# A change to a kernel

A Trainium2 kernel in raw Bass. Each change is traced through the code before it is run; then its result is given, and at the end why.

## The inputs

From the reference program:

~~~python
kernel_name = 'mk_decoder_postln_d1_seqx_r2_d645f7'
~~~

The reference program's inputs, by name, type and shape:

~~~text
x: float32 [32, 100, 512]
ctx_1024: float32 [32, 722, 512]
L0_attn_Wq: float32 [512, 512]
L0_attn_Wk: float32 [512, 512]
L0_attn_Wv: float32 [512, 512]
L0_attn_Wo: float32 [512, 512]
L0_attn_bo: float32 [512]
L0_attn_w: float32 [16]
L0_attn_v: float32 [16]
L0_xattn_Wq: float32 [512, 512]
L0_xattn_bq: float32 [512]
L0_xattn_Wk: float32 [512, 512]
L0_xattn_bk: float32 [512]
L0_xattn_Wv: float32 [512, 512]
L0_xattn_bv: float32 [512]
L0_xattn_Wo: float32 [512, 512]
L0_xattn_bo: float32 [512]
L0_ffn_w_gate: int32 [1536, 512]
L0_ffn_w_up: int32 [1536, 512]
L0_ffn_w_down: int32 [512, 1536]
~~~

## The kernel

This version passes the check below. Parts that the changes do not touch are left out, as marked.

~~~python
from contextlib import ExitStack
import concourse.bass as bass
from concourse import mybir
B, T, S, D, H = 32, 100, 722, 512, 16
HD = D // H
F = 1536
P = 128
KD = D // P
KF = F // P
N = B * T
GT = 640
NG = N // GT
TT = GT // P
HALF = GT // 2
HALF_P = P // 2
QUADS = H // 4
QT = 4 * T
# ... lines 18 to 29 left out
def wait(eng, sem, value):
    if isinstance(value, int) and value <= 0:
        return
    eng.wait_ge(sem, value)
def wait_apart(eng, sem, value, passed):
    wait(eng, sem, value)
    eng.sem_inc(passed, 1)
def later(g):
    return not isinstance(g, int) or g > 0
def col(base, width):
    return slice(base, base + width) if isinstance(base, int) else bass.ds(base, width)
def products(pe, out, terms, chunks, lhs, rhs):
    last = None
    for k in range(chunks):
        for n, (a, b) in enumerate(terms):
            last = pe.matmul(out, lhs(a, k), rhs(b, k),
# ... lines 46 to 59 left out
def wrap_high(act, target, sem_high, done, sem_wrapped):
    act.wait_ge(sem_high, done)
    for k in range(KD):
        act.activation(target[0][:, k, :, P:], target[0][:, k, :, 0:HALF_P].bitcast(F32), ACT.Copy).then_inc(sem_wrapped, 1)
def wrap_low(dve, target, sem_low, done, sem_wrapped):
    dve.wait_ge(sem_low, done)
    for k in range(KD):
        dve.tensor_copy(target[1][:, k, :, P:], target[1][:, k, :, 0:HALF_P].bitcast(F32)).then_inc(sem_wrapped, 1)
def split_weights(raws, targets, staging, sem_loaded, sem_high, sem_low, present=0):
# ... lines 69 to 71 left out
    def load(sp, which=every):
        for n in which:
            wait(sp, sem_high, KD * (n - 1))
            wait(sp, sem_low, KD * (n - 1))
            sp.dma_start(staging[n % 2], raws[n]).then_inc(sem_loaded[n % 2], 16)
    def chunk(tile, k):
        return tile[:, k, :] if len(tile.shape) == 3 else tile[:, k, :, 0:P]
    def raw(n, k):
        rows = staging[n % 2][:, k, :]
        return rows if len(targets[n][0].shape) == 3 else rows.rearrange("p (m c) -> p m c", c=P)
    def high(act, which=every, chunks=range(KD)):
        for n in which:
            for k in chunks:
                wait(act, sem_loaded[n % 2], loaded(n))
                act.activation(chunk(targets[n][0], k), raw(n, k), ACT.Copy).then_inc(sem_high, 1)
    def low(dve, which=every, chunks=range(KD)):
        for n in which:
            for k in chunks:
                wait(dve, sem_high, KD * n + k + 1)
                wait(dve, sem_loaded[n % 2], loaded(n))
# ... lines 92 to 98 stand in the diff
    UNITS = 2 * HALVES + TT
    TOTAL = NG * UNITS
    BEFORE = 11
    V_RING = 3
    V_UNIT = (8, 9, 18, 19, 20)
    HH = H // 2
# ... lines 105 to 107 left out
    with ExitStack() as ctx, ExitStack() as of_attention, ExitStack() as of_units, ExitStack() as of_outputs:
        def sb(name, shape, dt=F32):
            return of_attention.enter_context(nc.sbuf_tensor("A_" + name, shape, dt))
        def right(held, name, shape, dt=F32):
            return held.enter_context(nc.sbuf_tensor(name, shape, dt, side="right"))
# ... lines 113 to 116 left out
        def psum(name):
            return ctx.enter_context(nc.psum_tensor("A_" + name, [P, 512], F32))
        staging = [right(ctx, f"wstage{i}", [P, KD, D]) for i in range(2)]
        ident = cross_w("ident", [P, P], F32)
        minus_half = cross_w("minus_half", [P, 1], F32)
        W = [Split(unit_sb, n, [P, KD, D]) for n in ("wq", "wk", "wv")]
# ... lines 123 to 131 left out
        qs = [sb(f"q{i}", [P, QUADS, T]) for i in range(2)]
        ks = [sb(f"k{i}", [P, QUADS, T]) for i in range(2)]
# ... lines 134 to 136 left out
        pT = [sb(f"pT{i}", [T, 4, T]) for i in range(2)]
        neg_max = sb("neg_max", [T, 2, H])
        rowsum, inv = sb("rowsum", [T, 2, HH]), sb("inv", [T, 2, HH])
        oo = [sb(f"o{i}", [P, QUADS, T]) for i in range(2)]
        ps_s = ctx.enter_context(nc.psum_tensor("A_ps_s", [P, 4, 512], F32))
        ps_t, ps_o = psum("ps_t"), psum("ps_o")
# ... lines 143 to 149 left out
        next_loaded, consts = sem("A_next_loaded"), sem("A_consts")
# ... lines 151 to 156 left out
        s_done, rel_done, max_done, sub_done = (sem("A_" + n) for n in ("s_done", "rel_done", "max_done", "sub_done"))
        exp_done, sum_done, inv_done, norm_done = (sem("A_" + n) for n in ("exp_done", "sum_done", "inv_done", "norm_done"))
        t_done, pT_done, pv_done, o_done = (sem("A_" + n) for n in ("t_done", "pT_done", "pv_done", "o_done"))
# ... lines 160 to 168 left out
        def slot(s, i):
            first, last = units_before(s), units_before(s + 1)
# ... lines 171 to 191 left out
        cross = [WrappedSplit(cross_w, "cross_wk"), Split(cross_w, "cross_wv", [P, KD, D])]
        ps_y, ps_tx = ps_a, [ps_s[:, 0, :], ps_s[:, 1, :]]
        ps_q = [ps_s[:, 2, :], ps_s[:, 3, :], ps_t[:, :], ps_o[:, :]]
        b_loaded = sem("C_b_loaded")
# ... lines 196 to 198 left out
        o_high, o_low = sem("C_o_high"), sem("C_o_low")
        xb_loaded, xb_done = sem("C_x_loaded"), sem("C_xb_done")
        y_done, r_done, stat_done, mv_done, eps_done = (sem("C_" + n) for n in
                                                        ("y_done", "r_done", "stat_done", "mv_done", "eps_done"))
# ... lines 203 to 209 stand in the diff
        with nc.Block() as block:
            c_load, c_high, c_low = split_weights([r.rearrange("(k p) n -> p k n", p=P) for r in raws], norm_w + cross,
                                                  [t[:, :, :] for t in staging], w_loaded_c, w_high_c, w_low_c, present=2)
            @block.sync
            def _(sp):
                x_cols = xT.rearrange("(k p) t -> p k t", p=P)
                tiled = [d.rearrange("(m p) t -> p m t", p=P) for d in (q_d, k_d, o_d)]
                def load_x(g):
# ... lines 218 to 220 left out
                    sp.dma_start(xraw[:, :, :], x_cols[:, :, col(g * GT, GT)]).then_inc(x_loaded, 16)
                def store_unit(u):
                    g, r = divmod(u, UNITS)
                    if r in V_UNIT:
                        n = TT * g + V_UNIT.index(r)
                        sp.wait_ge(unit_out, u + 1)
                        sp.dma_start(v_d[col(n * P, P), :], v_out[n % V_RING][:, :]).then_inc(v_stored[n % V_RING], 16)
# ... lines 228 to 233 left out
                def load_qk(b):
                    g, r = divmod(b * T + T - 1, GT)
                    wait(sp, s_done, b - 1)
                    for which, dst in ((0, qs), (1, ks)):
                        sp.wait_ge(qk_stored[which][r // HALF], 16 * (g + 1))
                        sp.dma_start(dst[b % 2][:, :, :], tiled[which][:, :, col(b * T, T)]).then_inc(qk_loaded[b % 2], 16)
                def load_v(b):
                    n = (b * T + T - 1) // P
                    wait(sp, pv_done, QUADS * (b - 2))
                    sp.wait_ge(v_stored[n % V_RING], 16 * (n // V_RING + 1))
                    sp.dma_start(vs[b % 3][:, :], v_d[col(b * T, T), :]).then_inc(v_loaded[b % 3], 16)
                def store_o(b):
                    sp.wait_ge(o_done, b + 1)
                    sp.dma_start(tiled[2][:, :, col(b * T, T)], oo[b % 2][:, :, :]).then_inc(o_stored[b % 2], 16)
# ... lines 248 to 259 left out
                def store_q(g):
                    for m in range(KD):
                        sp.wait_ge(qf_done, QU * g + 2 * (m + 1))
                        sp.dma_start(cq_d.rearrange("(m p) t -> p m t", p=P)[:, m, col(g * GT, GT)],
                                     qo[:, m, :]).then_inc(q_stored, 16)
# ... lines 265 to 362 left out
                def normalise(b, half):
                    pool.wait_ge(inv_done, 2 * b + half + 1)
                    part = e[b % 2][:, HH * half:HH * (half + 1), :]
                    pool.tensor_tensor(part, part, inv[:, half, :].unsqueeze(2).broadcast_to([T, HH, T]), ALU.mult)\
                        .then_inc(norm_done, 1)
# ... lines 368 to 435 left out
                def exps(b, half):
                    act.wait_ge(sub_done, 2 * b + half + 1)
                    wait(act, t_done, QUADS * (b - 1))
                    part = slice(HH * half, HH * (half + 1))
                    act.activation(e[b % 2][:, part, :], s_rel[b % 2][:, part, :], ACT.Exp).then_inc(exp_done, 1)
# ... lines 441 to 446 left out
                def take_result(b):
                    act.wait_ge(pv_done, QUADS * (b + 1))
                    wait(act, o_stored[b % 2], 16 * (b // 2))
                    act.activation(oo[b % 2][:, :, :], ps_o[:, 0:QT].rearrange("p (m t) -> p m t", m=QUADS),
                                   ACT.Copy).then_inc(o_done, 1)
# ... lines 452 to 573 left out
                def normalise(n):
                    dve.wait_ge(rstd_done, n + 1)
                    if n >= TT and n % TT == 0:
                        dve.wait_ge(x1_stored, 16 * (n // TT))
                    dve.tensor_scalar(x1[:, n % TT, :], r[n % 2][:, :], mv[n % 2][:, 0:1], rstd[n % 2][:, 0:1],
                                      ALU.subtract, ALU.mult).then_inc(x1_done, 1)
# ... lines 580 to 665 left out
            def _(pe):
# ... lines 667 to 688 left out
                def scores(b):
                    pe.wait_ge(qk_loaded[b % 2], 32 * (b // 2 + 1))
                    wait(pe, rel_done, b)
                    for m in range(QUADS):
                        for j in range(4):
                            r = slice(HD * j, HD * (j + 1))
                            last = pe.matmul(ps_s[0:T, j, m * T:(m + 1) * T], qs[b % 2][r, m, :], ks[b % 2][r, m, :],
                                             start=True, stop=True, tile_position=(HD * j, 0))
                    last.then_inc(s_done, 1)
                def transposes(b, bank):
                    pe.wait_ge(norm_done, 2 * b + bank // 2 + 1)
                    wait(pe, pT_done, QUADS * b + bank)
                    for m in range(4):
                        last = pe.transpose(ps_t[0:T, m * T:(m + 1) * T], e[b % 2][:, 4 * bank + m, :], ident[0:T, 0:T])
                    last.then_inc(t_done, 1)
                def weighted_sum(b, bank):
                    if bank == 0:
                        pe.wait_ge(v_loaded[b % 3], 16 * (b // 3 + 1))
                        wait(pe, o_done, b)
                    pe.wait_ge(pT_done, QUADS * b + bank + 1)
                    for m in range(4):
                        c = (4 * m + bank) * HD
                        last = pe.matmul(ps_o[HD * m:HD * (m + 1), bank * T:(bank + 1) * T], vs[b % 3][:, c:c + HD],
                                         pT[bank % 2][:, m, :], start=True, stop=True, tile_position=(0, HD * m))
                    last.then_inc(pv_done, 1)
# ... lines 714 to 720 left out
                def transpose_x1(g, i):
# ... lines 722 to 724 left out
                    for k in range(KD):
                        last = pe.transpose(ps_tx[n % 2][:, k * P:(k + 1) * P], x1[:, i, k * P:(k + 1) * P],
                                            ident[:, :])
                    last.then_inc(tx_done, 1)
                def project_q(g):
                    pe.wait_ge(tl_done, TT * (g + 1))
                    for u in range(QU):
                        n, m, h = QU * g + u, u // 2, u % 2
                        wait(pe, qf_done, n - 3)
                        products(pe, ps_q[u % 4][:, 0:HALF], SPLIT, KD,
                                 lambda a, k: norm_w[1][a][:, k, m * P:(m + 1) * P],
                                 lambda b, k: x1s[b][:, k, h * HALF:(h + 1) * HALF]).then_inc(q_done, 1)
# ... lines 737 to 747 left out
                pe.wait_ge(consts, 3)
                for s in range(B + 2):
                    b = s - 2
                    for i in range(4):
# ... lines 752 to 759 left out
                        if i == 2:
                            if s < B:
                                scores(s)
                            if b >= 0:
                                transposes(b, 3)
                    if b >= 0:
                        weighted_sum(b, 3)
# ... lines 767 to 769 left out
                pe.wait_ge(pT_done, QUADS * B)
                pe.wait_ge(o_done, B)
                for g in range(NG):
                    for i in range(TT):
                        transpose_x1(g, i)
                        if g + 1 < NG:
                            project_o(g + 1, i)
                    if g == 0:
# ... lines 778 to 793 stand in the diff
        def psum(name):
# ... lines 795 to 851 stand in the diff
            assert 2 * S <= (ST - 1) * D
            @block.sync
            def _(sp):
# ... lines 855 to 872 stand in the diff
                for c in range(2):
                    sp.dma_start(bk_c[1][HALF_P * c:HALF_P * (c + 1), :], bk[HALF_P * (1 - c):HALF_P * (2 - c), :])\
# ... lines 875 to 982 stand in the diff
                    dve.wait_ge(first_loaded[k], 16)
# ... lines 984 to 1003 stand in the diff
                    m, half = u // 2, u % 2
                    cols = slice(half * HALF_P, half * HALF_P + P)
                    keys = slice(0, KN) if half == 0 else slice(S - KN, S)
                    if u == 0:
                        pe.wait_ge(c_low, KD * (b + 1))
                    wait_bank(pe, "k", b, u)
                    products(pe, bank("k", b, u)[:, 0:KN], SPLIT, KD,
                             lambda a, k: W[0][a][:, k, m, cols],
                             lambda a, k: cs[b % 2][a][:, k, keys]).then_inc(u_done, 1)
                def values_unit(b, i):
                    rows = P if i < ST - 1 else LAST
                    wait_bank(pe, "v", b, i)
# ... lines 1016 to 1081 stand in the diff
        def sb(name, shape, dt=F32):
            return ctx.enter_context(nc.sbuf_tensor("E_" + name, shape, dt))
        def psum(name):
            return ctx.enter_context(nc.psum_tensor("E_" + name, [P, 512], F32))
        with nc.sbuf_tensor("E_w_f32", [P, PIECES, F], F32) as w_f32:
            pass
        w_f32r = sb("w_f32r", [P, PIECES, F], F32R)
        with nc.sbuf_tensor("E_below", [P, 2 * KF * GT - SLOTS * F], F32):
            with nc.sbuf_tensor("E_w_int", [P, SLOTS, F], I32) as w_int:
                pass
        hs = Split(sb, "hidden", [P, KF, GT])
        wos = Split(sb, "wo", [P, KD, D])
# ... lines 1094 to 1105 left out
        minus_half, ident = sb("minus_half", [P, 1]), sb("ident", [P, P])
        biggest1, biggest_all = sb("biggest1", [P, 1]), sb("biggest_all", [P, 1])
        inexact = sb("inexact", [P, 1], I32)
        ps_g, ps_u = [psum(f"ps_g{i}") for i in range(2)], [psum(f"ps_u{i}") for i in range(2)]
        ps_t = [psum(f"ps_t{i}") for i in range(2)]
        ps_y, ps_d = psum("ps_y"), psum("ps_d")
# ... lines 1112 to 1115 left out
        b_loaded, consts = sem("E_b_loaded"), sem("E_consts")
# ... lines 1117 to 1119 left out
        y_done, t_done, th_done, tl_done = (sem("E_" + n) for n in ("y_done", "t_done", "th_done", "tl_done"))
        gu_done, silu_done, h_done, hh_done, hl_done = (sem("E_" + n) for n in
                                                        ("gu_done", "silu_done", "h_done", "hh_done", "hl_done"))
        d_done = sem("E_d_done")
        sum_done = {n: sem("E_sum_" + n) for n in "ab"}
        stat_done = {n: sem("E_stat_" + n) for n in "ab"}
        mv_done = {n: sem("E_mv_" + n) for n in "ab"}
# ... lines 1127 to 1133 stand in the diff
        def groups(eng, body):
            body(0)
            with eng.Fori(1, NG - 1) as g:
                body(g)
        def slot_count(g, i):
            return (TT - i % 2 + 1) // 2 * g + i // 2
        def piece(n):
            if n < 2 * KD:
                return (w_gate, w_up)[n // KD][n % KD * P:(n % KD + 1) * P, :]
            k = (n - 2 * KD) * (KF // KD)
            return w_down[k * P:(k + KF // KD) * P, :].rearrange("(a p) n -> p a n", p=P)
        def place(t, n):
            return t[:, n, :] if n < 2 * KD else t[:, n, :].rearrange("p (a n) -> p a n", n=D)
        with nc.Block() as block:
            @block.sync
            def _(sp):
                o_rows = o_d.rearrange("(k p) t -> p k t", p=P)
                def load_o(g):
                    if later(g):
                        sp.wait_ge(o_low, KD * g)
                    sp.dma_start(oraw[:, :, :], o_rows[:, :, col(g * GT, GT)]).then_inc(o_loaded, 16)
# ... lines 1155 to 1161 left out
                def store(g, i):
                    n = TT * g + i
                    sp.wait_ge(norm_done["b"], n + 1)
                    dst = out.rearrange("(t p) n -> t p n", p=P)
                    sp.dma_start(dst[n] if isinstance(n, int) else
                                 dst[bass.ds(n, 1)].rearrange("a p n -> (a p) n"), y[i % 2][:, :])\
                      .then_inc(stored[i % 2], 16)
                sp.dma_start(x2[:, 0:KD, :], wo.rearrange("(k p) n -> p k n", p=P)).then_inc(wo_loaded, 16)
                sp.dma_start(bo_b[:, :], bo.rearrange("(a n) -> a n", a=1).broadcast_to([P, D])).then_inc(b_loaded, 16)
# ... lines 1171 to 1193 left out
                sp.wait_ge(stored[0], 16 * ((TT + 1) // 2) * NG)
                sp.wait_ge(stored[1], 16 * (TT // 2) * NG)
            @block.gpsimd
            def _(pool):
                pool.memset(minus_half[:, :], -0.5).then_inc(consts, 1)
                pool.memset(ident[:, :], 0.0).then_inc(consts, 1)
                pool.wait_ge(consts, 2)
                pool.affine_select(out=ident[:, :], in_=ident[:, :], compare_op=ALU.not_equal, fill=1.0,
                                   base=0, pattern=[[-1, P]], channel_multiplier=1).then_inc(consts, 1)
                pool.wait_ge(b_loaded, 16)
# ... lines 1204 to 1304 left out
                def normalise(name, n, dst):
                    dve.wait_ge(rstd_done[name], n + 1)
                    dve.tensor_scalar(dst, r[name][:, :], mv[name][:, 0:1], rstd[name][:, 0:1],
                                      ALU.subtract, ALU.mult).then_inc(norm_done[name], 1)
# ... lines 1309 to 1374 left out
            def _(pe):
# ... lines 1376 to 1382 left out
                def transpose_x2(g, i):
                    n = TT * g + i
                    pe.wait_ge(norm_done["a"], n + 1)
                    wait(pe, tl_done, n if i == 0 else n - 1)
                    for k in range(KD):
                        last = pe.transpose(ps_t[i % 2][:, k * P:(k + 1) * P], x2[:, i, k * P:(k + 1) * P],
                                            ident[:, :])
                    last.then_inc(t_done, 1)
                def feed_forward(w, view):
                    both = ((0, 0), (0, 1))
                    def gate_and_up(g):
                        for u in range(HU):
# ... lines 1395 to 1400 left out
                            for ps, first in ((ps_g, 0), (ps_u, KD)):
                                last = products(pe, ps[u % 2][:, 0:HALF], both, KD,
                                                lambda a, k: w[:, first + k, c * P:(c + 1) * P],
                                                lambda a, k: view(acts[a][:, k, h * HALF:(h + 1) * HALF]))
                            last.then_inc(gu_done, 1)
# ... lines 1406 to 1431 left out
                pe.wait_ge(consts, 3)
# ... lines 1433 to 1442 left out
def build_decoder(nc, x, xT, ctxT, a_wq, a_wk, a_wv, a_wo, a_bo, a_w, a_v,
                  x_wq, x_bq, x_wk, x_bk, x_wv, x_bv, x_wo, x_bo, w_gate, w_up, w_down, out):
    with ExitStack() as ctx:
        def sem(name):
# ... lines 1447 to 1452 stand in the diff
        biggest = ctx.enter_context(nc.sbuf_tensor("biggest", [P, 3], F32))
# ... lines 1454 to 1463 stand in the diff
    import numpy as np
    import concourse.bacc as bacc
    from concourse.bass_utils import run_bass_kernel_spmd
    def columns(bias):
        return np.asarray(bias).reshape(KD, P).T
    tokens = np.asarray(x).reshape(N, D)
    given = {
        "x": tokens, "xT": tokens.T, "ctxT": np.asarray(ctx_1024).transpose(0, 2, 1),
        "a_wq": L0_attn_Wq, "a_wk": L0_attn_Wk, "a_wv": L0_attn_Wv, "a_wo": L0_attn_Wo, "a_bo": L0_attn_bo,
        "a_w": L0_attn_w, "a_v": L0_attn_v,
        "x_wq": np.asarray(L0_xattn_Wq).T, "x_bq": columns(L0_xattn_bq),
        "x_wk": np.asarray(L0_xattn_Wk).T, "x_bk": columns(L0_xattn_bk),
        "x_wv": np.asarray(L0_xattn_Wv).T, "x_bv": columns(L0_xattn_bv),
        "x_wo": np.asarray(L0_xattn_Wo).T, "x_bo": L0_xattn_bo,
        "w_gate": np.asarray(L0_ffn_w_gate).T, "w_up": np.asarray(L0_ffn_w_up).T,
        "w_down": np.asarray(L0_ffn_w_down).T,
# ... lines 1480 to 1490 left out
~~~

## The check

Each version is built for the chip and then run in the instruction-level simulator with its race detector on. The run must end, and the outputs must be finite and agree with the reference within bounds. A version can fail by a data race, a semaphore race, a deadlock, NaN or inf, wrong values, a read of memory that it has not written, or a refusal by the build. The simulator fills memory that was never written with NaN and refuses most reads of bytes that still belong to an earlier tile.

## Change 1, to the kernel above

~~~diff
--- before.py
+++ after.py
@@ -92,7 +92,7 @@
                 dve.tensor_tensor(chunk(targets[n][1], k), raw(n, k),
                                   chunk(targets[n][0], k).bitcast(F32), ALU.subtract).then_inc(sem_low, 1)
     return load, high, low
-def phase_self_attention(nc, sem, xT, wq, wk, wv, w, v, q_d, k_d, v_d, o_d, x, bo, bq, x1_d, cq_d, raws, cross_w,
+def phase_self_attention(nc, sem, passed, xT, wq, wk, wv, w, v, q_d, k_d, v_d, o_d, x, bo, bq, x1_d, cq_d, raws, cross_w,
                          w_gate, w_up, w_down, biggest):
     next_w = raws[0:2]
     HALVES = 2 * KD
@@ -203,7 +203,7 @@
         rstd_done, x1_done, x1_stored = sem("C_rstd_done"), sem("C_x1_done"), sem("C_x1_stored")
         tx_done, th_done, tl_done = sem("C_t_done"), sem("C_th_done"), sem("C_tl_done")
         q_done, qf_done = sem("C_q_done"), sem("C_qf_done")
-        q_stored, passed = sem("C_q_stored"), sem("C_passed")
+        q_stored = sem("C_q_stored")
         int_loaded, int_max = [sem(f"C_int_loaded{j}") for j in range(3)], sem("C_int_max")
         biggest_done = sem("C_biggest_done")
         assert KD <= NG - 1
@@ -778,16 +778,21 @@
                         pe.wait_ge(w_low_c, 2 * KD)
                     project_q(g)
     return cross
-def phase_cross_attention(nc, sem, ctxT, cq_d, W, bk, bv, o_d):
+def phase_cross_attention(nc, sem, passed, ctxT, cq_d, W, bk, bv, o_d):
     ST = -(-S // P)
     LAST = S - (ST - 1) * P
     SH = S // 2
     KN = SH + 1
     PAIRS = H // 2
     KU = 2 * QUADS
-    U = KU + ST
-    V_AT = {1: 0, 2: 1, 3: 2, 5: 3, 6: 4, 7: 5}
-    SUM_AT = {1: (-1, 3), 3: (0, 0), 5: (0, 1), 7: (0, 2)}
+    BLOCKS = P // 32
+    QB = T // BLOCKS
+    RUN = ST * 32
+    STEPS = PAIRS * B
+    SUM_AFTER = 5
+    V_STEP = (4, 6, 7, 8, 10, 11)
+    PIECE_STEP = (4, 5, 7, 8)
+    FIRST = -6
     with ExitStack() as ctx:
         def sb(name, shape, dt=F32):
             return ctx.enter_context(nc.sbuf_tensor("D_" + name, shape, dt))
@@ -795,57 +800,72 @@
             return ctx.enter_context(nc.psum_tensor("D_" + name, [P, 512], F32))
         craw = [sb(f"craw{i}", [P, S]) for i in range(2)]
         cs = [Split(sb, f"ctx{i}", [P, KD, S]) for i in range(2)]
-        ks = [sb(f"keys{i}", [P, QUADS, 2, KN]) for i in range(2)]
+        ks = sb("keys", [P, QUADS, 2, KN])
         vs = [sb(f"values{i}", [P, ST, D]) for i in range(2)]
-        qs = [sb(f"queries{i}", [P, PAIRS, T]) for i in range(2)]
-        e = [sb(f"e{i}", [T, ST * P]) for i in range(4)]
-        pT = [sb(f"pT{i}", [P, ST, QT]) for i in range(2)]
+        qraw = sb("qraw", [P, PAIRS, T])
+        qs = sb("queries", [P, PAIRS, BLOCKS, 32])
+        e = [sb(f"e{i}", [P, 2, ST * P]) for i in range(2)]
+        turned = [sb(f"turned{i}", [P, BLOCKS, 4, RUN]) for i in range(2)]
+        pT = [sb(f"pT{i}", [P, BLOCKS, 4, RUN]) for i in range(2)]
         oo = [sb(f"o{i}", [P, QUADS, T]) for i in range(2)]
         bk_c, bv_c = [sb(f"bk_c{i}", [P, KD]) for i in range(2)], sb("bv_c", [P, KD])
-        neg_max, rowsum, inv = (sb(n, [T, 4]) for n in ("neg_max", "rowsum", "inv"))
-        ident = sb("ident", [P, P])
-        ps_s = [ctx.enter_context(nc.psum_tensor(f"D_ps_s{i}", [P, 1024], F32)) for i in range(2)]
-        ps_t = [psum(f"ps_t{i}") for i in range(2)]
+        neg_max, rowsum, inv = (sb(n, [P, 4]) for n in ("neg_max", "rowsum", "inv"))
+        ps_s = [ctx.enter_context(nc.psum_tensor(f"D_ps_s{i}", [P, 1024], F32)) for i in range(3)]
         ps_p = [psum(f"ps_p{i}") for i in range(2)]
         b_loaded, consts = sem("D_b_loaded"), sem("D_consts")
         c_loaded = [sem("D_c_loaded0"), sem("D_c_loaded1")]
         first_loaded = [sem(f"D_first_loaded{k}") for k in range(KD)]
         c_high, c_low = sem("D_c_high"), sem("D_c_low")
-        q_loaded = [sem("D_q_loaded0"), sem("D_q_loaded1")]
+        q_loaded, q_done = sem("D_q_loaded"), sem("D_q_done")
         u_done, k_done, v_done = sem("D_u_done"), sem("D_k_done"), sem("D_v_done")
         s_done, max_done, exp_done = sem("D_s_done"), sem("D_max_done"), sem("D_exp_done")
-        inv_done, norm_done, t_done = sem("D_inv_done"), sem("D_norm_done"), sem("D_t_done")
-        taken, pv_done, o_done = sem("D_taken"), sem("D_pv_done"), sem("D_o_done")
-        stored, passed = [sem("D_stored0"), sem("D_stored1")], sem("D_passed")
-        def both_banks(s):
-            return ps_s[s % 2][0:T, :].rearrange("p (a c) -> p a c", a=2)[:, :, 0:SH]
-        held = [("k", 0, u) for u in range(KU)] + [("v", 0, i) for i in range(ST)]
-        unit_count = {}
+        inv_done, turn_done = sem("D_inv_done"), sem("D_turn_done")
+        norm_done = [sem("D_norm_done0"), sem("D_norm_done1")]
+        moved = [sem(f"D_moved{m}") for m in range(QUADS)]
+        stayed = sem("D_stayed")
+        pv_done, o_done = sem("D_pv_done"), sem("D_o_done")
+        stored = [sem("D_stored0"), sem("D_stored1")]
+        def both_banks(n):
+            return ps_s[n % 3][:, :].rearrange("p (a c) -> p a c", a=2)[:, :, 0:SH]
+        def moved_count(quad):
+            return 16 * BLOCKS * (BLOCKS - 1) * (quad // QUADS + 1)
+        def moved_sem(quad):
+            return moved[quad % QUADS]
+        unit_at, sum_at, piece_at, queries_at = {}, {}, {}, {}
         for b in range(B):
+            for u in range(KU):
+                unit_at.setdefault(PAIRS * (b - 1) + u + 2, []).append(("k", b, u))
+            for i in range(ST):
+                unit_at.setdefault(PAIRS * (b - 1) + V_STEP[i], []).append(("v", b, i))
+            for m in range(QUADS):
+                sum_at[PAIRS * b + 2 * m + SUM_AFTER] = QUADS * b + m
             for i in range(PAIRS):
-                if i in SUM_AT and b + SUM_AT[i][0] >= 0:
-                    held.append(("o", b + SUM_AT[i][0], SUM_AT[i][1]))
-                if b + 1 < B:
-                    held.append(("k", b + 1, i))
-                    if i in V_AT:
-                        held.append(("v", b + 1, V_AT[i]))
-        held.append(("o", B - 1, QUADS - 1))
-        turn = {item: n for n, item in enumerate(held)}
-        for item in held:
-            if item[0] != "o":
-                unit_count[item] = len(unit_count) + 1
+                queries_at.setdefault(PAIRS * (b - 1) + min(i + 2, PAIRS - 1), []).append((b, i))
+            for k in range(KD):
+                if b > 0:
+                    piece_at.setdefault(PAIRS * (b - 2) + PIECE_STEP[k], []).append((b, k))
+        for s in unit_at:
+            unit_at[s].sort()
+        every_step = range(FIRST, STEPS + SUM_AFTER)
+        turn, unit_count, before = {}, {}, []
+        for s in every_step:
+            for item in ([("o", sum_at[s], 0)] if s in sum_at else []) + unit_at.get(s, []):
+                turn[item] = len(before)
+                before.append(item)
+                if item[0] != "o":
+                    unit_count[item] = len(unit_count) + 1
         def bank(*item):
             return ps_p[turn[item] % 2]
         def wait_bank(pe, *item):
             if turn[item] < 2:
                 return
-            kind, b, n = held[turn[item] - 2]
+            kind, b, n = before[turn[item] - 2]
             if kind == "k":
                 pe.wait_ge(k_done, KU * b + n + 1)
             elif kind == "v":
                 pe.wait_ge(v_done, ST * b + n + 1)
             else:
-                pe.wait_ge(o_done, QUADS * b + n + 1)
+                pe.wait_ge(o_done, b + 1)
         with nc.Block() as block:
             spare = vs[1][:, :, :].rearrange("p a n -> p (a n)")
             first_raw = [craw[0][:, :], craw[1][:, :], spare[:, 0:S], spare[:, S:2 * S]]
@@ -855,18 +875,25 @@
                 c_rows = ctxT.rearrange("b (k p) t -> b p k t", p=P)
                 o_rows = o_d.rearrange("(m p) t -> p m t", p=P)
                 q_rows = cq_d.rearrange("(g r) t -> r g t", r=HALF_P)
-                def load_ctx(b):
-                    for k in range(KD):
-                        wait(sp, c_low, KD * b + k - 1)
-                        sp.dma_start(craw[k % 2][:, :], c_rows[b, :, k, :]).then_inc(c_loaded[k % 2], 16)
+                def load_ctx(b, k):
+                    wait(sp, c_low, KD * b + k - 1)
+                    sp.dma_start(craw[k % 2][:, :], c_rows[b, :, k, :]).then_inc(c_loaded[k % 2], 16)
                 def load_q(b):
-                    wait(sp, s_done, PAIRS * (b - 1))
+                    wait(sp, q_done, PAIRS * b)
                     for c in range(2):
-                        sp.dma_start(qs[b % 2][HALF_P * c:HALF_P * (c + 1), :, :], q_rows[:, :, col(b * T, T)])\
-                          .then_inc(q_loaded[b % 2], 16)
+                        sp.dma_start(qraw[HALF_P * c:HALF_P * (c + 1), :, :], q_rows[:, :, col(b * T, T)])\
+                          .then_inc(q_loaded, 16)
                 def store(b):
                     sp.wait_ge(o_done, QUADS * (b + 1))
                     sp.dma_start(o_rows[:, :, col(b * T, T)], oo[b % 2][:, :, :]).then_inc(stored[b % 2], 16)
+                def move(quad):
+                    sp.wait_ge(turn_done, 4 * quad + 4)
+                    wait(sp, pv_done, quad - 1)
+                    for d in range(1, BLOCKS):
+                        for a in (0, 2, 1, 3):
+                            j = (a + d) % BLOCKS
+                            sp.dma_start(pT[quad % 2][32 * j:32 * (j + 1), a, :, :],
+                                         turned[quad % 2][32 * a:32 * (a + 1), j, :, :]).then_inc(moved_sem(quad), 16)
                 for k in range(KD):
                     sp.dma_start(first_raw[k], c_rows[0, :, k, :]).then_inc(first_loaded[k], 16)
                 sp.dma_start(bk_c[0][:, :], bk).then_inc(b_loaded, 16)
@@ -875,108 +902,141 @@
                       .then_inc(b_loaded, 16)
                 sp.dma_start(bv_c[:, :], bv).then_inc(b_loaded, 16)
                 load_q(0)
-                load_ctx(1)
+                for k in range(KD):
+                    load_ctx(1, k)
                 for b in range(B):
                     if b + 1 < B:
                         load_q(b + 1)
+                    if b > 0:
+                        move(QUADS * b - 1)
                     if b + 2 < B:
-                        load_ctx(b + 2)
+                        load_ctx(b + 2, 0)
+                        load_ctx(b + 2, 1)
+                    move(QUADS * b)
                     if b > 0:
                         store(b - 1)
+                    move(QUADS * b + 1)
+                    if b + 2 < B:
+                        load_ctx(b + 2, 2)
+                        load_ctx(b + 2, 3)
+                    move(QUADS * b + 2)
+                move(QUADS * B - 1)
                 store(B - 1)
                 for par in range(2):
                     sp.wait_ge(stored[par], 16 * (B // 2))
             @block.gpsimd
             def _(pool):
-                pool.memset(ident[:, :], 0.0).then_inc(consts, 1)
-                pool.wait_ge(consts, 1)
-                pool.affine_select(out=ident[:, :], in_=ident[:, :], compare_op=ALU.not_equal, fill=1.0,
-                                   base=0, pattern=[[-1, P]], channel_multiplier=1).then_inc(consts, 1)
-                for i in range(4):
-                    pool.memset(e[i][:, S:ST * P], 0.0).then_inc(consts, 1)
+                def keep_diagonal(quad, pieces, queries):
+                    pool.wait_ge(turn_done, 4 * quad + 4)
+                    wait(pool, pv_done, quad - 1)
+                    pool.wait_ge(c_low, KD + pieces)
+                    pool.wait_ge(q_done, queries)
+                    for a in range(BLOCKS):
+                        rows = slice(32 * a, 32 * (a + 1))
+                        pool.tensor_copy(pT[quad % 2][rows, a, :, :], turned[quad % 2][rows, a, :, :])\
+                            .then_inc(stayed, 1)
+                        pool.wait_ge(stayed, BLOCKS * quad + a + 1)
+                def block_queries(b, i):
+                    pool.wait_ge(q_loaded, 32 * (b + 1))
+                    wait(pool, s_done, PAIRS * (b - 1) + i + 1)
+                    pool.tensor_copy(qs[:, i, :, 0:QB], qraw[:, i, :].rearrange("p (a q) -> p a q", a=BLOCKS))\
+                        .then_inc(q_done, 1)
+                def split_piece(b, k):
+                    if k == 0:
+                        wait(pool, u_done, max((unit_count[i] for i in unit_count if i[1] == b - 2), default=0))
+                    wait_apart(pool, c_loaded[k % 2], 32 * (b - 1) + 16 * (k // 2) + 16, passed)
+                    pool.tensor_copy(cs[b % 2][0][:, k, :], craw[k % 2][:, :]).then_inc(c_high, 1)
+                    pool.wait_ge(c_high, KD * b + k + 1)
+                    pool.tensor_tensor(cs[b % 2][1][:, k, :], craw[k % 2][:, :],
+                                       cs[b % 2][0][:, k, :].bitcast(F32), ALU.subtract).then_inc(c_low, 1)
                 for i in range(2):
+                    pool.memset(e[i][:, :, S:ST * P], 0.0).then_inc(consts, 1)
                     pool.memset(vs[i][:, ST - 1, :], 0.0).then_inc(consts, 1)
+                pool.memset(qs[:, :, :, :], 0.0).then_inc(consts, 1)
+                pool.wait_ge(consts, 5)
                 pool.wait_ge(c_low, KD)
-                for b in range(1, B):
-                    for k in range(KD):
-                        n = KD * b + k
-                        if k == 0:
-                            wait(pool, u_done, U * (b - 1))
-                        wait_apart(pool, c_loaded[k % 2], 32 * (b - 1) + 16 * (k // 2) + 16, passed)
-                        pool.tensor_copy(cs[b % 2][0][:, k, :], craw[k % 2][:, :]).then_inc(c_high, 1)
-                        pool.wait_ge(c_high, n + 1)
-                        pool.tensor_tensor(cs[b % 2][1][:, k, :], craw[k % 2][:, :],
-                                           cs[b % 2][0][:, k, :].bitcast(F32), ALU.subtract).then_inc(c_low, 1)
+                pieces = queries = 0
+                for s in range(-PAIRS, STEPS + 2):
+                    if s > 0 and s % 2 == 0:
+                        keep_diagonal(s // 2 - 1, pieces, queries)
+                    for b, i in queries_at.get(s, []):
+                        block_queries(b, i)
+                        queries += 1
+                    for b, k in piece_at.get(s, []):
+                        split_piece(b, k)
+                        pieces += 1
             @block.scalar
             def _(act):
+                def take_keys(b, u):
+                    act.wait_ge(u_done, unit_count["k", b, u])
+                    wait(act, s_done, PAIRS * (b - 1) + u // 2 * 2 + 2)
+                    act.activation(ks[:, u // 2, u % 2, :], bank("k", b, u)[:, 0:KN], ACT.Identity,
+                                   bias=bk_c[u % 2][:, u // 2:u // 2 + 1]).then_inc(k_done, 1)
                 def take_values(b, i):
                     rows = P if i < ST - 1 else LAST
                     act.wait_ge(u_done, unit_count["v", b, i])
                     if i == 0:
                         wait(act, pv_done, QUADS * (b - 1))
                     act.activation(vs[b % 2][0:rows, i, :], bank("v", b, i)[0:rows, 0:D], ACT.Copy).then_inc(v_done, 1)
-                def take_tiles(n):
-                    h, quad = n % H, n // 4
-                    for half in range(2):
-                        act.wait_ge(t_done, 2 * n + 1 + half)
-                        if h % 4 == 0 and half == 0:
-                            wait(act, pv_done, quad - 1)
-                        act.activation(pT[quad % 2][:, 3 * half:3 * half + 3, h % 4 * T:(h % 4 + 1) * T],
-                                       ps_t[half][:, 0:3 * T].rearrange("p (a t) -> p a t", a=3),
-                                       ACT.Copy).then_inc(taken, 1)
                 def exps(n):
                     act.wait_ge(max_done, n + 1)
-                    wait(act, t_done, 2 * n - 6)
-                    wait(act, inv_done, n - 3)
-                    act.activation(e[n % 4][:, 0:S].rearrange("p (a b) -> p a b", a=2), both_banks(n), ACT.Exp,
-                                   bias=neg_max[:, n % 4:n % 4 + 1],
+                    wait(act, turn_done, 2 * (n // 2) - 2)
+                    act.activation(e[n // 2 % 2][:, n % 2, 0:S].rearrange("p (a b) -> p a b", a=2), both_banks(n),
+                                   ACT.Exp, bias=neg_max[:, n % 4:n % 4 + 1],
                                    accum_out=rowsum[:, n % 4:n % 4 + 1]).then_inc(exp_done, 1)
+                def normalise_second(s):
+                    act.wait_ge(inv_done, 2 * s + 2)
+                    head = e[s % 2][:, 1, 0:S]
+                    act.activation(head, head, ACT.Copy, scale=inv[:, 2 * (s % 2) + 1:2 * (s % 2) + 2])\
+                       .then_inc(norm_done[1], 1)
                 for k in range(KD):
                     act.wait_ge(first_loaded[k], 16)
                     act.activation(cs[0][0][:, k, :], first_raw[k], ACT.Copy).then_inc(c_high, 1)
-                act.wait_ge(consts, 8)
-                for i in range(ST):
-                    take_values(0, i)
-                for b in range(B):
-                    for i in range(PAIRS):
-                        n = H * b + 2 * i
-                        if b + 1 < B and i - 1 in V_AT:
-                            take_values(b + 1, V_AT[i - 1])
-                        if b > 0 and i == 0:
-                            take_values(b, ST - 1)
-                        if n > 0:
-                            take_tiles(n - 2)
-                        exps(n)
-                        exps(n + 1)
-                        if n > 0:
-                            take_tiles(n - 1)
-                take_tiles(H * B - 2)
-                take_tiles(H * B - 1)
+                act.wait_ge(consts, 5)
+                act.wait_ge(b_loaded, 64)
+                for s in range(FIRST, STEPS):
+                    if s >= 0:
+                        exps(2 * s)
+                        exps(2 * s + 1)
+                    for kind, b, n in unit_at.get(s, []):
+                        if kind == "k":
+                            take_keys(b, n)
+                    if s >= 0:
+                        normalise_second(s)
+                    for kind, b, n in unit_at.get(s, []):
+                        if kind == "v":
+                            take_values(b, n)
             @block.vector
             def _(dve):
-                def take_keys(b, u):
-                    dve.wait_ge(u_done, unit_count["k", b, u])
-                    if u == 0:
-                        wait(dve, s_done, PAIRS * (b - 1))
-                    dve.tensor_scalar(ks[b % 2][:, u // 2, u % 2, :], bank("k", b, u)[:, 0:KN],
-                                      bk_c[u % 2][:, u // 2:u // 2 + 1], None, ALU.add).then_inc(k_done, 1)
                 def maximum(n):
                     dve.wait_ge(s_done, n // 2 + 1)
                     wait(dve, exp_done, n - 3)
                     dve.tensor_reduce(neg_max[:, n % 4:n % 4 + 1], both_banks(n), AX.XY, ALU.max, negate=True)\
                        .then_inc(max_done, 1)
-                def normalise(n):
+                def inverse(n):
                     dve.wait_ge(exp_done, n + 1)
-                    wait(dve, norm_done, n - 3)
+                    wait(dve, norm_done[n % 2], n // 2 - 1)
                     dve.reciprocal(inv[:, n % 4:n % 4 + 1], rowsum[:, n % 4:n % 4 + 1]).then_inc(inv_done, 1)
-                    dve.wait_ge(inv_done, n + 1)
-                    dve.tensor_scalar(e[n % 4][:, 0:S], e[n % 4][:, 0:S], inv[:, n % 4:n % 4 + 1], None, ALU.mult)\
-                       .then_inc(norm_done, 1)
-                def take_result(b, m):
-                    dve.wait_ge(pv_done, QUADS * b + m + 1)
+                def normalise_first(s):
+                    dve.wait_ge(inv_done, 2 * s + 1)
+                    head = e[s % 2][:, 0, 0:S]
+                    dve.tensor_scalar(head, head, inv[:, 2 * (s % 2):2 * (s % 2) + 1], None, ALU.mult)\
+                       .then_inc(norm_done[0], 1)
+                def turn_blocks(s, h):
+                    quad = s // 2
+                    dve.wait_ge(norm_done[h], s + 1)
+                    if quad > 1:
+                        dve.wait_ge(moved_sem(quad - 2), moved_count(quad - 2))
+                        dve.wait_ge(stayed, BLOCKS * (quad - 1))
+                    dve.transpose(turned[quad % 2][:, :, 2 * (s % 2) + h, :].rearrange("p j (t r) -> p t j r", r=32),
+                                  e[s % 2][:, h, :].rearrange("p (t j r) -> p t j r", j=BLOCKS, r=32))\
+                       .then_inc(turn_done, 1)
+                def take_result(quad):
+                    b, m = quad // QUADS, quad % QUADS
+                    dve.wait_ge(pv_done, quad + 1)
                     if m == 0:
                         wait(dve, stored[b % 2], 16 * (b // 2))
-                    dve.tensor_scalar(oo[b % 2][:, m, :], bank("o", b, m)[:, 0:T], bv_c[:, m:m + 1], None, ALU.add)\
+                    dve.tensor_scalar(oo[b % 2][:, m, :], bank("o", quad, 0)[:, 0:T], bv_c[:, m:m + 1], None, ALU.add)\
                        .then_inc(o_done, 1)
                 for k in range(KD):
                     dve.wait_ge(c_high, k + 1)
@@ -984,20 +1044,20 @@
                     dve.tensor_tensor(cs[0][1][:, k, :], first_raw[k], cs[0][0][:, k, :].bitcast(F32),
                                       ALU.subtract).then_inc(c_low, 1)
                 dve.wait_ge(b_loaded, 64)
-                for u in range(KU):
-                    take_keys(0, u)
-                for b in range(B):
-                    for i in range(PAIRS):
-                        n = H * b + 2 * i
-                        maximum(n)
-                        maximum(n + 1)
-                        if i in SUM_AT and b + SUM_AT[i][0] >= 0:
-                            take_result(b + SUM_AT[i][0], SUM_AT[i][1])
-                        normalise(n)
-                        if b + 1 < B:
-                            take_keys(b + 1, i)
-                        normalise(n + 1)
-                take_result(B - 1, QUADS - 1)
+                dve.wait_ge(consts, 5)
+                for s in range(STEPS + SUM_AFTER):
+                    if s < STEPS:
+                        maximum(2 * s)
+                        maximum(2 * s + 1)
+                    if s in sum_at:
+                        take_result(sum_at[s])
+                    for h in range(2):
+                        if 0 < s <= STEPS:
+                            turn_blocks(s - 1, h)
+                        if s < STEPS:
+                            inverse(2 * s + h)
+                            if h == 0:
+                                normalise_first(s)
             @block.tensor
             def _(pe):
                 def keys_unit(b, u):
@@ -1016,66 +1076,47 @@
                     products(pe, bank("v", b, i)[0:rows, 0:D], SPLIT, KD,
                              lambda a, k: cs[b % 2][a][:, k, i * P:i * P + rows],
                              lambda a, k: W[1][a][:, k, :]).then_inc(u_done, 1)
-                def scores(b, i):
-                    n, m = H * b + 2 * i, i // 2
-                    if i == 0:
-                        pe.wait_ge(q_loaded[b % 2], 32 * (b // 2 + 1))
+                def scores(s):
+                    b, i = s // PAIRS, s % PAIRS
+                    m = i // 2
+                    pe.wait_ge(q_done, s + 1)
                     pe.wait_ge(k_done, KU * b + 2 * m + 2)
-                    wait(pe, exp_done, n)
+                    wait(pe, exp_done, 2 * s - 1)
                     for half in range(2):
                         for j in range(2):
                             r = HD * (2 * ((i + half) % 2) + j)
-                            last = pe.matmul(ps_s[j][0:T, 512 * half:512 * half + SH],
-                                             qs[b % 2][r:r + HD, i, :],
-                                             ks[b % 2][r:r + HD, m, half, half:half + SH],
+                            last = pe.matmul(ps_s[(2 * s + j) % 3][:, 512 * half:512 * half + SH],
+                                             qs[r:r + HD, i, :, :].rearrange("p a q -> p (a q)"),
+                                             ks[r:r + HD, m, half, half:half + SH],
                                              start=True, stop=True, tile_position=(r, 0))
                     last.then_inc(s_done, 1)
-                def transposes(n):
-                    pe.wait_ge(norm_done, n + 1)
-                    for half in range(2):
-                        wait(pe, taken, 2 * n - 1 + half)
-                        for i in range(3):
-                            t = 3 * half + i
-                            last = pe.transpose(ps_t[half][:, i * T:(i + 1) * T], e[n % 4][:, t * P:(t + 1) * P],
-                                                ident[0:T, 0:T])
-                        last.then_inc(t_done, 1)
-                def weighted_sum(b, m):
-                    quad = QUADS * b + m
-                    pe.wait_ge(taken, 8 * quad + 8)
+                def weighted_sum(quad):
+                    b, m = quad // QUADS, quad % QUADS
+                    pe.wait_ge(moved_sem(quad), moved_count(quad))
+                    pe.wait_ge(stayed, BLOCKS * (quad + 1))
                     if m == 0:
                         pe.wait_ge(v_done, ST * (b + 1))
-                    wait_bank(pe, "o", b, m)
-                    out = bank("o", b, m)
+                    wait_bank(pe, "o", quad, 0)
+                    out = bank("o", quad, 0)
                     for i in range(ST):
                         for j in range(4):
                             c = m * P + j * HD
                             last = pe.matmul(out[HD * j:HD * (j + 1), 0:T], vs[b % 2][:, i, c:c + HD],
-                                             pT[m % 2][:, i, j * T:(j + 1) * T],
+                                             pT[quad % 2][:, :, j, 32 * i:32 * i + QB],
                                              start=(i == 0), stop=(i == ST - 1), tile_position=(0, HD * j))
                     last.then_inc(pv_done, 1)
-                for u in range(KU):
-                    keys_unit(0, u)
-                for i in range(ST):
-                    values_unit(0, i)
-                pe.wait_ge(consts, 8)
-                for b in range(B):
-                    for i in range(PAIRS):
-                        n = H * b + 2 * i
-                        scores(b, i)
-                        if i in SUM_AT and b + SUM_AT[i][0] >= 0:
-                            weighted_sum(b + SUM_AT[i][0], SUM_AT[i][1])
-                        if n > 0:
-                            transposes(n - 2)
-                        if b + 1 < B:
-                            keys_unit(b + 1, i)
-                        if n > 0:
-                            transposes(n - 1)
-                        if b + 1 < B and i in V_AT:
-                            values_unit(b + 1, V_AT[i])
-                transposes(H * B - 2)
-                transposes(H * B - 1)
-                weighted_sum(B - 1, QUADS - 1)
-def phase_feed_forward(nc, sem, o_d, x1_d, wo, bo, w_gate, w_up, w_down, biggest, out):
+                pe.wait_ge(consts, 5)
+                for s in every_step:
+                    if 0 <= s < STEPS:
+                        scores(s)
+                    if s in sum_at:
+                        weighted_sum(sum_at[s])
+                    for kind, b, n in unit_at.get(s, []):
+                        if kind == "k":
+                            keys_unit(b, n)
+                        else:
+                            values_unit(b, n)
+def phase_feed_forward(nc, sem, passed, o_d, x1_d, wo, bo, w_gate, w_up, w_down, biggest, out):
     PIECES = 3 * KD
     SLOTS = 4
     with ExitStack() as ctx:
@@ -1127,7 +1168,7 @@
         eps_done = {n: sem("E_eps_" + n) for n in "ab"}
         rstd_done = {n: sem("E_rstd_" + n) for n in "ab"}
         norm_done = {n: sem("E_norm_" + n) for n in "ab"}
-        stored, passed = [sem("E_stored0"), sem("E_stored1")], sem("E_passed")
+        stored = [sem("E_stored0"), sem("E_stored1")]
         HU = 2 * KF
         def unit(u):
             return 2 * (u // 4) + u % 2, u // 2 % 2
@@ -1447,6 +1488,7 @@
             return ctx.enter_context(nc.semaphore(name))
         def dram(name, shape):
             return nc.dram_tensor(name, shape, F32, kind="Internal").ap()
+        passed = sem("passed")
         q_d, k_d, v_d = dram("self_q", [D, N]), dram("self_k", [D, N]), dram("self_v", [N, D])
         o_d, x1_d = dram("self_o", [D, N]), dram("x1", [N, D])
         cq_d, co_d = dram("cross_q", [D, N]), dram("cross_o", [D, N])
@@ -1454,10 +1496,10 @@
         with ExitStack() as outer:
             def cross_w(name, shape, dt):
                 return outer.enter_context(nc.sbuf_tensor(name, shape, dt))
-            held = phase_self_attention(nc, sem, xT, a_wq, a_wk, a_wv, a_w, a_v, q_d, k_d, v_d, o_d, x, a_bo, x_bq,
-                                        x1_d, cq_d, (a_wo, x_wq, x_wk, x_wv), cross_w, w_gate, w_up, w_down, biggest)
-            phase_cross_attention(nc, sem, ctxT, cq_d, held, x_bk, x_bv, co_d)
-        phase_feed_forward(nc, sem, co_d, x1_d, x_wo, x_bo, w_gate, w_up, w_down, biggest, out)
+            held = phase_self_attention(nc, sem, passed, xT, a_wq, a_wk, a_wv, a_w, a_v, q_d, k_d, v_d, o_d, x, a_bo,
+                                        x_bq, x1_d, cq_d, (a_wo, x_wq, x_wk, x_wv), cross_w, w_gate, w_up, w_down, biggest)
+            phase_cross_attention(nc, sem, passed, ctxT, cq_d, held, x_bk, x_bv, co_d)
+        phase_feed_forward(nc, sem, passed, co_d, x1_d, x_wo, x_bo, w_gate, w_up, w_down, biggest, out)
 def kernel(x, ctx_1024, L0_attn_Wq, L0_attn_Wk, L0_attn_Wv, L0_attn_Wo, L0_attn_bo, L0_attn_w, L0_attn_v,
            L0_xattn_Wq, L0_xattn_bq, L0_xattn_Wk, L0_xattn_bk, L0_xattn_Wv, L0_xattn_bv, L0_xattn_Wo, L0_xattn_bo,
            L0_ffn_w_gate, L0_ffn_w_up, L0_ffn_w_down):
~~~

### Trace

1. The hunks, in order.
- Signatures and `build_decoder`: one semaphore `passed` replaces C_passed, D_passed and E_passed.
- Constants: `BLOCKS=4`, `QB=25`, `RUN=192`, `STEPS=256`, and the step tables.
- Buffers: `ks` and `qs` become single, `qraw` and `turned` are new, `e` and `pT` are reshaped, and `ident` goes. PSUM becomes three two-bank `ps_s` plus two `ps_p`.
- Semaphores: `q_done`, `turn_done`, `moved[4]`, `stayed` and two `norm_done`.
- Schedule: `unit_at`, `sum_at`, `piece_at`, `queries_at`, `before`; `wait_bank` for "o" now counts quads.
- Sync: `move`, and `load_ctx` by piece. Pool: diagonal copies, queries, pieces. Scalar: keys and the second normalisation. Vector: block transposes. Tensor: new scores and sums, no transposes.

2. Does `passed` create a wait that several increments can meet? The printed use is `eng.sem_inc(passed, 1)` after a wait; no printed line waits on it. Every phase receives it as an argument, so the name resolves.

3. Does the space hold? PSUM: 3×2 + 2 = 8 banks, exactly full. SBUF per partition: craw 5776, cs 46208, ks 11584, vs 24576, qraw 3200, qs 4096, e 12288, turned 24576, pT 24576, oo 3200, small ones about 100: about 160200. Visible held weights are 24576 (wrapped wk, 192 columns per chunk) and 16384 (wv), plus ident and scraps near 600. That gives about 201800 against about 208 KiB, the usable size the Trainium skill gives for SBUF. The margin is about 11 KB; some `cross_w` lines may be left out.

4. Is the transposed layout right? `turned` is written as `p j (t r) -> p t j r` from `e` as `(t j r)`, both [128,6,4,32]. After 32×32 block transposes, `turned[32a+r, j, head, 32t+q]` holds query q of block a at key 128t+32j+r. `move` sends rows 32a, slot j to rows 32j, slot a; `keep_diagonal` does j=a. So `pT[32j+r, a, head, 32t+q]` has its key at partition 32j+r. The product reads `pT[quad % 2][:, :, j, 32 * i:32 * i + QB]`, 4×25 = 100 columns in query order, matching `out[..., 0:T]` in count. The AP is four-dimensional with a contiguous run of 32; the Trainium skill allows DVE 32×32 blocks and gives no contrary rule.

5. Can padding bring NaN? `qs` is zeroed whole and only `0:QB` is rewritten, so padded queries score 0 and exp is finite. `e[:, :, S:768]` and the last tile of each `vs` are zeroed, with `qs` five memsets; scalar, vector and tensor all wait `consts, 5`. The first pieces in `vs[1]` end at 1444, below 2560, so the memset misses them.

6. Are the `ps_s` slots safe with three? Step s writes heads 2s and 2s+1, over heads 2s-3 and 2s-2. `wait(pe, exp_done, 2 * s - 1)` covers heads to 2s-2; `max_done` precedes each exp. Within a step the four matmuls hit four banks, so no two row tiles share one.

7. Are `e`, `inv` and `neg_max` reused safely? At s=2, exps wait turn_done 2, both turns of step 0. `inverse(4)` waits norm_done[0] ≥ 1, `inverse(5)` norm_done[1] ≥ 1: step 0 in each case. `maximum(4)` waits exp_done 1. `turn_blocks(s,h)` waits norm_done[h] ≥ s+1. Each count closes.

8. Does one `ks` get overwritten early? `take_keys(b,u)` waits s_done 8(b-1)+2(u//2)+2, both scores of pair m. At b=1, u=3 that is 4: scores 2 and 3 done, the readers of m=1. For b=0 the values are ≤ 0 and skipped. `scores` waits k_done 8b+2m+2 before reading. Bias comes after `b_loaded, 64`: four DMAs.

9. Queries: `block_queries(1,0)` waits q_loaded 64 and s_done 1; `load_q(1)` waits q_done 8, so `qraw` is free. The next 32 increments cannot start before all pool waits of the batch have passed.

10. Moves: 12 DMAs of 16 give 192 per quad on `moved[quad%4]`; the wait is for the full 192·(quad//4+1). Quad 4 shares with quad 0: `move(4)` waits turn_done 20 and pv_done 3, after vector waited for quad 0 (in quad 2's turns) and after `weighted_sum(0)`. No partial count can pass. `turned` is rewritten only after `moved` and `stayed` of quad-2; `pT` only after pv_done quad-1, which covers quad-2.

11. Does Sync's queue jam? b=0: `load_q(1)` needs q_done 8 (pool step -1), `load_ctx(2,0)` c_low 7 (step -1), `load_ctx(2,1)` c_low 8 (step 0), `move(0)`, `move(1)` turn_done 8 (vector step 4), `load_ctx(2,2)` c_low 9 (pool step 4), then 10 (step 5), `move(2)` at step 6. The sum of quad 0 is at tensor step 5, needing only `move(0)`; quad 2 is at step 9. b=1: `load_q(2)` needs q_done 16 at pool step 7, `move(3)` at step 8, ctx pieces at 7 and 8, `move(4)` at 10, `store(0)` o_done 4 at step 11, `move(5)` at 12, c_low 13 at pool step 12. Every entry is satisfiable by earlier work. At the end `move(127)` needs turn_done 512, vector step 256, inside `range(261)`; pool's step 256 copies quad 127; its sum is at 259.

12. Pool: `split_piece(2,0)` at step 4 waits for the last unit of batch 0, values 5 at step 3. `keep_diagonal(1)` at step 4 waits turn_done 8 at vector step 4. No loop back arises. Pieces of b=1 finish at step 0, before tensor's `keys_unit(1,0)` at step 2.

13. `ps_p` banks: the tensor program follows the same order as `before`: sum, keys, values. A unit waiting on a sum waits o_done quad+1, raised by vector after `maximum` of that step, which needs only `scores(s)`, already issued. Scalar takes keys before values, as sorted. `v_done 6(b+1)` precedes the sum at 8b+5, since values 5 are at 8b+3; `vs` is reused after pv_done 4(b-1), reached by step 8(b-1)+3.

14. New scalar operands: Identity with a [P,1] bias and Copy with a [P,1] scale agree with the Trainium skill's `func(scale * in + bias)`. Pool touches only SBUF.

15. No fault was found. The riskiest access is the reuse of `turned` and `pT` under twelve parallel DMAs, closed by `dve.wait_ge(moved_sem(quad - 2), moved_count(quad - 2))` with the `stayed` wait. What remains open is acceptance of the four-dimensional transpose operand and unseen held buffers. The forecast is a pass.

Verdict before the run: it passes the check (chance of passing: 80 in 100).

### Result

The version passed the check. It also gave the right result on a Trainium2 chip.

## Why change 1 passed

A near version failed with a data race:

~~~text
RaceCondition: Serialization hazard (Pool instruction with Q7 core 2 reading SBUF partitions 32-47 then Pool instruction with Q7 core 0 reading SBUF partitions 32-47): the earlier instruction is Pool instruction #243 and engine Pool is only synchronized with Pool instructions through #242 when the current instruction issues; two Q7 cores both reading, or both writing, the same 16 SBUF partitions at the same time can corrupt data and hang the Pool engine (seen on trn2 hardware). Make the Pool engine wait for the earlier instruction's completion before it issues the current one.
Earlier instruction:
[cut]
~~~

From that version to this one:

~~~diff
--- before.py
+++ after.py
@@ -927,11 +927,14 @@
             @block.gpsimd
             def _(pool):
-                def keep_diagonal(quad):
+                def keep_diagonal(quad, pieces, queries):
                     pool.wait_ge(turn_done, 4 * quad + 4)
                     wait(pool, pv_done, quad - 1)
+                    pool.wait_ge(c_low, KD + pieces)
+                    pool.wait_ge(q_done, queries)
                     for a in range(BLOCKS):
                         rows = slice(32 * a, 32 * (a + 1))
                         pool.tensor_copy(pT[quad % 2][rows, a, :, :], turned[quad % 2][rows, a, :, :])\
                             .then_inc(stayed, 1)
+                        pool.wait_ge(stayed, BLOCKS * quad + a + 1)
                 def block_queries(b, i):
                     pool.wait_ge(q_loaded, 32 * (b + 1))
@@ -953,11 +956,14 @@
                 pool.wait_ge(consts, 5)
                 pool.wait_ge(c_low, KD)
+                pieces = queries = 0
                 for s in range(-PAIRS, STEPS + 2):
                     if s > 0 and s % 2 == 0:
-                        keep_diagonal(s // 2 - 1)
+                        keep_diagonal(s // 2 - 1, pieces, queries)
                     for b, i in queries_at.get(s, []):
                         block_queries(b, i)
+                        queries += 1
                     for b, k in piece_at.get(s, []):
                         split_piece(b, k)
+                        pieces += 1
             @block.scalar
             def _(act):
~~~

The change adds Pool instructions that start at different partitions. `block_queries` and `split_piece` start at partition 0, so core 2 serves partitions 32-47. The diagonal copy with `a = 1` starts at partition 32, so core 0 serves the same 16.

The near version's message reports that pairing: core 2, then core 0, both reading 32-47, with Pool synchronized only through #242. The earlier instruction is likely the subtraction of `split_piece(1, 3)` at step 0. Its own `pool.wait_ge(c_high, KD * b + k + 1)` covers the copy just before it, and nothing on Pool then waited for `c_low`. The later one is likely the `a = 1` copy of `keep_diagonal(0)` at step 2. The message does not name the pair.

`pool.wait_ge(c_low, KD + pieces)` now holds the copies until every subtraction is complete, four from Vector plus `pieces` from Pool. `pool.wait_ge(q_done, queries)` does the same for the query copies. `pool.wait_ge(stayed, BLOCKS * quad + a + 1)` covers the other direction, copies before later full-width work; that direction alone was not run.

The Trainium skill says only that consecutive Pool instructions are no barrier between cores, and speaks of stale reads.

The trace in hindsight. The forecast was right. Steps 6 to 13 decided it by closing the slot, bank and queue waits, but none looked at which Q7 core serves which partitions; step 12 treats Pool only for cycles, so the main risk went unexamined.

Step 11 is false in "needing only `move(0)`": `weighted_sum(0)` also waits `stayed` 4 and `v_done` 6. Step 13 is false in "which needs only `scores(s)`": `maximum` also waits `exp_done` n - 3. Step 15 names too few waits: the `moved` and `stayed` waits on Vector free `turned`, while the reuse of `pT` is closed by the `pv_done` waits in `move` and `keep_diagonal`, as step 10 says. None of these upsets the conclusion.

The result settles step 15's doubts over the transpose operand, and step 3's over held buffers in left-out lines.

To carry over. When a change gives Pool instructions operands that start at different partitions, check that each is separated from its neighbours on Pool by a wait on completion or an explicit drain, even where both only read and the data are unrelated.
